# State-space, windowed-attention and mixture-of-experts layers over batched sequences

A Trainium2 kernel in raw Bass, and a series of changes to it. Each change is traced through the code, then its result is given.

The kernel runs blocks of phases; most phases pair an expert feed-forward network of 32 chunks with side streams for a state-space layer, attention, layer norms and routing. On every compute engine `interleave` issues chunk `c` and then the side-stream pieces whose slot has come, the smallest slot first; PE runs integer slots in the middle of its chunk. The gate and mix matmuls rotate through three `pg` banks numbered by `ring`, the up matmuls through two `pu` banks, and the streams through two `side_ps` banks handed out in PE's order, each use waiting for the use two back to be freed. Activations pass through the three-slot `h_b`, are split into high and low float32r parts, and feed the down matmul four chunks later. Explicit semaphores order all engines, and each block ends with a barrier and a semaphore clear.

## The inputs

The reference program's inputs, by name, type and shape:

~~~text
L0_attn_a_x: float32 [8, 512, 128]
L0_attn_a_W_in: float32 [128, 128]
L0_attn_a_Kx: float32 [64, 1, 3]
L0_attn_a_Kz: float32 [64, 1, 3]
L0_attn_a_W_xproj: float32 [24, 64]
L0_attn_a_W_dt: float32 [64, 8]
L0_attn_a_b_dt: float32 [64]
L0_attn_a_A_log: float32 [64, 8]
L0_attn_a_D: float32 [64]
L0_attn_a_W_out: float32 [128, 128]
L0_attn_b_Wq: float32 [128, 128]
L0_attn_b_bq: float32 [128]
L0_attn_b_Wk: float32 [128, 128]
L0_attn_b_bk: float32 [128]
L0_attn_b_Wv: float32 [128, 128]
L0_attn_b_bv: float32 [128]
L0_attn_b_Wo: float32 [128, 128]
L0_attn_b_bo: float32 [128]
L0_ffn_w_router: float32 [128, 8]
L0_ffn_w_gating: float32 [128, 8]
L0_ffn_w_gate: float32 [8, 128, 512]
L0_ffn_w_up: float32 [8, 128, 512]
L0_ffn_w_down: float32 [8, 512, 128]
~~~

## The kernel

This version passes the check below. Parts that the changes do not touch are left out, as marked.

~~~python
import contextlib
import numpy as np
import concourse.bass as bass
from concourse import mybir
from concourse.alu_op_type import AluOpType as ALU
F32 = mybir.dt.float32
F32R = mybir.dt.float32r
ACT = mybir.ActivationFunctionType
AX = mybir.AxisListType.X
B, L, D = 8, 512, 128
P = 128
TT = L // P
INNER, DSTATE, DTRANK = 64, 8, 8
KT = INNER * DSTATE // P
HEADS, HD = 16, 8
CHUNK, LEFT = 10, 25
QT = 100
NQT = -(-L // QT)
KW = QT + LEFT + 1
E, F = 8, 512
NCH = E * F // P
CPE = F // P
LAG = 4
HH_SSM, HH_ATT = (0, 2), (0, 1, 2, 3)
FORM_ATT = "tanh"
HEAD_ATT = 28
EPS = 1e-5
NEG = -1e30
_COLS = {}
DBG = {}
def _layout():
    at = 0
# ... lines 33 to 42 left out
NPACK = _layout()
NRAW = _COLS["w_in"][0]
def build(nc, x_d, pack_d, wg_d, wu_d, wd_d, out_d):
    ctx = contextlib.ExitStack()
    with ctx:
        def sb(name, shape, dt=F32):
            return ctx.enter_context(nc.sbuf_tensor(name, shape, dt))
        def sem(name):
            s = ctx.enter_context(nc.semaphore(name))
            sems.append(s)
            return s
        sems = []
        pack = sb("pack", [P, NPACK - NRAW])
        def pk(name):
            at, n = _COLS[name]
            return pack[:, at - NRAW:at - NRAW + n] if at >= NRAW else raw[:, at:at + n]
# ... lines 59 to 101 left out
        NU = 8 * KW
# ... lines 103 to 113 left out
        XW = L + 2
# ... lines 115 to 120 left out
        pg = [ctx.enter_context(nc.psum_tensor(f"pg{i}", [P, L], F32)) for i in range(3)]
        pu = [ctx.enter_context(nc.psum_tensor(f"pu{i}", [P, L], F32)) for i in range(2)]
        pd = ctx.enter_context(nc.psum_tensor("pd", [P, L], F32))
        side_ps = [ctx.enter_context(nc.psum_tensor(f"ps{i}", [P, L], F32)) for i in range(2)]
# ... lines 125 to 145 left out
            def __init__(self, eng, s):
                self.eng, self.s, self.n = eng, s, 0
            def count(self, ins):
                self.n += 1
                ins.then_inc(self.s, 1)
            def wait(self):
                self.eng.wait_ge(self.s, self.n)
            def __call__(self, ins):
                self.count(ins)
                self.wait()
        class Banks:
            def __init__(self):
                self.n = {}
                self.sf = {}; self.sr = {}
            def take(self, pe, name):
                u = self.n[name] = len(self.n)
                self.sf[u] = DBG.get("pe")
                if u >= 2:
                    pe.wait_ge(bank_free[u % 2], u // 2)
                return side_ps[u % 2]
            def ps(self, name):
                return side_ps[self.n[name] % 2]
            def fill(self, ins, name):
                ins.then_inc(bank_full[self.n[name] % 2], 1)
            def wait(self, eng, name):
                u = self.n[name]
                eng.wait_ge(bank_full[u % 2], u // 2 + 1)
            def free(self, ins, name):
                self.sr[self.n[name]] = DBG.get("cur")
                ins.then_inc(bank_free[self.n[name] % 2], 1)
            def wait_free(self, eng, name):
                u = self.n[name]
                eng.wait_ge(bank_free[u % 2], u // 2 + 1)
        def split3(out, w, x_parts, first=True, last=True):
            nc.tensor.matmul(out, w[0], x_parts[0], start=first, stop=False)
            nc.tensor.matmul(out, w[0], x_parts[1], start=False, stop=False)
            return nc.tensor.matmul(out, w[1], x_parts[0], start=False, stop=last)
        def pairs(rows_d):
            return rows_d.rearrange("(i r) l d -> i r l d", r=2)
        def rows(x):
            return x[:, :, :].rearrange("p t d -> p (t d)")
# ... lines 187 to 190 left out
        def norm_dve(dve, link, kind, k, x, xn):
# ... lines 192 to 199 left out
            for t in range(TT):
                nc.vector.tensor_scalar(xn[:, t, :], x[:, t, :], mv[:, t, 0:1], rstd[:, t:t + 1],
                                        ALU.subtract, ALU.mult).then_inc(out, 1)
        def norm_pool(pool, link, kind, k):
            stats, rstd_done, _ = ln_sems[kind]
# ... lines 205 to 207 left out
        def norm_pe(pe, b, kind, k, name, xn):
            ps = b.take(pe, name)
            pe.wait_ge(ln_sems[kind][2], TT * (k + 1))
            for t in range(TT):
                last = nc.tensor.transpose(ps[:, t * P:(t + 1) * P], xn[:, t, :], ident)
            b.fill(last, name)
        class Finish:
            @staticmethod
            def programs():
                return dict(pe=Finish.pe, dve=Finish.dve)
            @staticmethod
            def pe(pe, link, b, ph, k):
                yield ph.o
                name = (ph, "fin")
                ps = b.take(pe, name)
                if not ph.first:
                    pe.wait_ge(ffn_ready, ph.m)
                for t in range(TT):
                    last = nc.tensor.transpose(ps[:, t * P:(t + 1) * P], ffn_out[:, t * P:(t + 1) * P], ident)
                b.fill(last, name)
# ... lines 228 to 234 left out
        class Head:
            @staticmethod
            def programs():
                return dict(pe=Head.pe, act=Head.act, dve=Head.dve, pool=Head.pool)
            @staticmethod
            def at(ph):
                return ph.t_head
            @staticmethod
            def pe(pe, link, b, ph, k):
                t0, slot = ph.t_head, ph.slot
                yield t0 + 2
                norm_pe(pe, b, "ffn_ln", k, (ph, "ln2"), xn_arena)
                yield t0 + 4
                name = (ph, "route")
                ps = b.take(pe, name)
                pe.wait_ge(fx_f32, k + 1)
                for t in range(TT):
                    last = nc.tensor.matmul(ps[:, t * 2 * E:(t + 1) * 2 * E], fx[slot][:, t * P:(t + 1) * P],
                                            pk("w_route"), start=True, stop=True)
                b.fill(last, name)
                yield t0 + 7
                name = (ph, "mixT")
                ps = b.take(pe, name)
                pe.wait_ge(mix_ready, k + 1)
                for t in range(TT):
                    last = nc.tensor.transpose(ps[0:2 * E, t * P:(t + 1) * P], cwhl[:, t, :], ident)
                b.fill(last, name)
            @staticmethod
            def act(act, link, b, ph, k):
# ... lines 264 to 266 left out
                ps = b.ps((ph, "ln2"))
                nc.scalar.copy(fx[slot][:, :], ps[:, :]).then_inc(fx_f32, 1)
                nc.scalar.copy(fxh[slot][:, :], ps[:, :]).then_inc(fx_hi, 1)
                yield t0 + 5
                b.wait_free(act, (ph, "route"))
# ... lines 272 to 310 left out
            def pool(pool, link, b, ph, k):
                yield ph.t_head
                norm_pool(pool, link, "ffn_ln", k)
        class Ssm:
            @staticmethod
            def programs():
                return dict(pe=Ssm.pe, act=Ssm.act, dve=Ssm.dve, pool=Ssm.pool)
            @staticmethod
            def pe(pe, link, b, ph, k0):
                yield 2
                norm_pe(pe, b, "ssm_ln", k0, (ph, "ln1"), xn_arena)
                yield 4
                ps = b.take(pe, (ph, "win"))
                b.wait_free(pe, (ph, "ln1"))
                b.fill(nc.tensor.matmul(ps[:, :], pk("w_in"), sxT, start=True, stop=True), (ph, "win"))
                yield 8
                pe.wait_ge(xs_done, k0 + 1)
                ps = b.take(pe, (ph, "dt"))
                for v in range(2):
                    last = nc.tensor.matmul(ps[:, :], wdt[v][:, :], xs, start=v == 0, stop=v == 1)
                b.fill(last, (ph, "dt"))
                for k in range(KT):
                    for w, name in ((0, (ph, "b", k)), (DSTATE, (ph, "c", k))):
                        yield 8 + 3 * k + (w > 0)
                        ps = b.take(pe, name)
                        for v in range(2):
                            last = nc.tensor.matmul(ps[:, :],
                                                    wbc[v][:, w + 2 * k:w + 2 * k + 2, :].rearrange("p a b -> p (a b)"),
                                                    xs, start=v == 0, stop=v == 1)
                        b.fill(last, name)
                yield 23
                ps = b.take(pe, (ph, "proj"))
                pe.wait_ge(y_done, KT * (k0 + 1))
                for t in range(TT):
                    out = ps[:, t * P:(t + 1) * P]
                    nc.tensor.matmul(out, tot[:, t * P:(t + 1) * P], pk("w_out_y"), start=True, stop=False)
                    last = nc.tensor.matmul(out, zb[0:INNER, t * P:(t + 1) * P], pk("w_out_z")[0:INNER, :],
                                            start=False, stop=True)
                b.fill(last, (ph, "proj"))
            @staticmethod
            def act(act, link, b, ph, k0):
                yield 3
                b.wait(act, (ph, "ln1"))
                b.free(nc.scalar.copy(sxT, b.ps((ph, "ln1"))[:, :]), (ph, "ln1"))
                yield 6
                b.wait_free(act, (ph, "win"))
                nc.scalar.activation(xb2[0:INNER, :], cv[0:INNER, :], ACT.Silu).then_inc(silu_x, 1)
                nc.scalar.activation(xb2[INNER:P, :], cv[0:INNER, :], ACT.Silu).then_inc(silu_x, 1)
                act.wait_ge(silu_x, 3 * k0 + 2)
                nc.scalar.activation(xsm, xb2, ACT.Copy, scale=pk("lo_ssm")).then_inc(xs_m, 1)
                yield 7
                nc.scalar.activation(zb[0:INNER, :], cv[INNER:P, :], ACT.Silu).then_inc(silu_x, 1)
                for k in range(KT):
                    yield 9 + 3 * k
                    if k >= 1:
                        act.wait_ge(scan_done, KT * k0 + k)
                    b.wait(act, (ph, "b", k))
                    b.free(nc.scalar.activation(btile, b.ps((ph, "b", k))[:, :], ACT.Tanh), (ph, "b", k))
# ... lines 369 to 387 left out
            def dve(dve, link, b, ph, k0):
# ... lines 389 to 407 left out
                dve.wait_ge(dt_soft, k0 + 1)
                nc.vector.tensor_scalar(delta, delta, 1e-4, 1.0, ALU.max, ALU.min).then_inc(delta_done, 1)
                for k in range(KT):
                    yield 11 + 3 * k
# ... lines 412 to 415 left out
                    link(nc.vector.scalar_tensor_tensor(btile, d, 1.0, btile, ALU.subtract, ALU.mult))
                    nc.vector.tensor_tensor_scan(d, d, btile, 0.0, ALU.mult, ALU.add).then_inc(scan_done, 1)
                    if k == 0:
                        yield 13
                        dve.wait_ge(y_part, k0 + 1)
                        nc.vector.scalar_tensor_tensor(tot, xb2, pk("d_skip"), ctile[:, 0, :], ALU.mult,
                                                       ALU.add).then_inc(y_done, 1)
                yield 23
                b.wait(dve, (ph, "proj"))
# ... lines 425 to 429 left out
            def pool(pool, link, b, ph, k0):
                yield 0
                norm_pool(pool, link, "ssm_ln", k0)
                for k in range(KT):
                    yield 10 + 3 * k
                    b.wait_free(pool, (ph, "b", k))
                    nc.gpsimd.tensor_tensor(btile, btile, xb2, ALU.mult).then_inc(bx_done, 1)
                    yield 12 + 3 * k
                    b.wait_free(pool, (ph, "c", k))
                    pool.wait_ge(scan_done, KT * k0 + k + 1)
                    c = ctile[:, k % 2, :]
                    if k == 0:
                        nc.gpsimd.tensor_tensor(c, c, dec[:, 0, :], ALU.mult).then_inc(y_part, 1)
                    else:
                        link(nc.gpsimd.tensor_tensor(c, c, dec[:, k % 2, :], ALU.mult))
                        pool.wait_ge(y_done, KT * k0 + k)
                        nc.gpsimd.tensor_tensor(tot, tot, c, ALU.add).then_inc(y_done, 1)
        class Pre:
            @staticmethod
            def programs():
                return dict(pe=Pre.pe, act=Pre.act, dve=Pre.dve, pool=Pre.pool)
            @staticmethod
            def pe(pe, link, b, ph, k):
                t0 = ph.t_pre
                yield t0 + 2
                norm_pe(pe, b, "att_ln", k, (ph, "ln3"), xn_out)
                for g in range(4):
                    yield t0 + 5 + g
                    if g == 0:
                        b.wait_free(pe, (ph, "ln3"))
                    for w, name in ((wq, (ph, "q", g)), (wk, (ph, "k", g))):
                        ps = b.take(pe, name)
                        wa = [w[v][:, g, :, :, :].rearrange("p a b c -> p (a b c)") for v in range(2)]
                        b.fill(split3(ps[:, :], wa, (axh[:, 0:L], axl[:, 0:L])), name)
            @staticmethod
            def act(act, link, b, ph, k):
                t0 = ph.t_pre
                yield t0 + 3
                b.wait(act, (ph, "ln3"))
                nc.scalar.copy(axh[:, 0:L], b.ps((ph, "ln3"))[:, :]).then_inc(x_hi, 1)
                for g in range(4):
                    yield t0 + 5 + g
                    for j, v in enumerate("qk"):
                        b.wait(act, (ph, v, g))
                        dst = q3[:, g, :] if v == "q" else k3[:, g, 0:L]
                        nc.scalar.activation(dst, b.ps((ph, v, g))[:, :], ACT.Identity,
                                             bias=bq_lo[:, 4 * j + g:4 * j + g + 1], scale=pk("lo_" + v)).then_inc(q_lo_m, 1)
            @staticmethod
            def dve(dve, link, b, ph, k):
# ... lines 479 to 481 left out
                    yield t0 + s
                yield t0 + 4
                dve.wait_ge(x_hi, k + 1)
                b.free(nc.vector.tensor_tensor(axl[:, 0:L], b.ps((ph, "ln3"))[:, :], axh[:, 0:L].bitcast(F32),
                                               ALU.subtract), (ph, "ln3"))
                for g in range(4):
                    yield t0 + 5 + g
                    for j, v in enumerate("qk"):
                        dve.wait_ge(q_lo_m, 8 * k + 2 * g + j + 1)
                        dst = q3[:, g, :] if v == "q" else k3[:, g, 0:L]
                        b.free(nc.vector.scalar_tensor_tensor(dst, b.ps((ph, v, g))[:, :], pk("b_" + v)[:, g:g + 1],
                                                              dst.bitcast(F32), ALU.add, ALU.subtract), (ph, v, g))
            @staticmethod
# ... lines 495 to 497 left out
        UNITS = [(i, p) for i in range(NQT) for p in range(2)]
        NUNIT = len(UNITS)
        def size(i):
            nq = min(QT, L - i * QT)
            left = LEFT if i else 0
            return nq, nq + left, i * QT - left, LEFT - left
        class Att:
            @staticmethod
            def programs():
                return dict(pe=Att.pe, act=Att.act, dve=Att.dve, pool=Att.pool)
            @staticmethod
            def at(ph, n):
                return ph.t_att + 1 + (n * PACE[0]) // PACE[1]
            @staticmethod
            def end(ph):
                return Att.at(ph, NUNIT - 1) + 3
            @staticmethod
            def pe(pe, link, b, ph, k):
                at = lambda n: Att.at(ph, n)
                for half_v in range(2):
                    yield ph.t_att
                    name = (ph, "v", half_v)
# ... lines 520 to 529 left out
                def scores(n):
                    i, p = UNITS[n]
                    nq, nk, k0, _ = size(i)
                    nke = nk + nk % 2
                    for rr in range(2):
                        r, name = 2 * p + rr, (ph, "s", n, rr)
                        ps = b.take(pe, name)
                        for g in range(4):
                            last = nc.tensor.matmul(ps[0:nq, g * KW:g * KW + nke],
                                                    q3[32 * r:32 * r + 32, g, i * QT:i * QT + nq],
                                                    k3[32 * r:32 * r + 32, g, k0:k0 + nke], start=True, stop=True)
                        b.fill(last, name)
# ... lines 542 to 546 left out
                for n in range(NUNIT):
                    i, p = UNITS[n]
                    nq, nk, _, _ = size(i)
                    if n + 1 < NUNIT:
                        yield at(n + 1)
                        scores(n + 1)
                    yield at(n) + 3
                    pe.wait_ge(s_exp, NUNIT * k + n + 1)
                    for rr in range(2):
                        name = (ph, "t", n, rr)
                        ps = b.take(pe, name)
                        for g in range(4):
                            last = nc.tensor.transpose(ps[0:nk, g * QT:g * QT + nq], s_u[n % 2][0:nq, rr, g, 0:nk],
                                                       ident[0:nq, 0:nq])
                        b.fill(last, name)
                    yield at(n) + 3.5
                    name = (ph, "o", n)
                    ps = b.take(pe, name)
                    b.wait_free(pe, (ph, "t", n, 0))
                    b.wait_free(pe, (ph, "t", n, 1))
                    if n == 0:
                        b.wait_free(pe, (ph, "v", 1))
# ... lines 569 to 575 left out
                ps = b.take(pe, (ph, "attT"))
                b.wait_free(pe, (ph, "o", NUNIT - 1))
                for i in range(NQT):
                    nq = size(i)[0]
# ... lines 580 to 588 left out
            @staticmethod
            def act(act, link, b, ph, k):
                at = lambda n: Att.at(ph, n)
                for n in range(NUNIT):
                    i, p = UNITS[n]
                    nq, nk, _, _ = size(i)
                    yield at(n) + 2
                    act.wait_ge(s_sub, NUNIT * k + n + 1)
                    u = s_u[n % 2][0:nq, :, :, 0:nk]
                    nc.scalar.activation(u, u, ACT.Exp, scale=float(HD) ** -0.5).then_inc(s_exp, 1)
                    yield at(n) + 3
                    if n >= 1:
                        b.wait(act, (ph, "o", n - 1))
                    for rr in range(2):
                        name = (ph, "t", n, rr)
                        b.wait(act, name)
                        ps = b.ps(name)[0:nk, 0:4 * QT].rearrange("p (g q) -> p g q", g=4)[:, :, 0:nq]
# ... lines 606 to 610 left out
            def dve(dve, link, b, ph, k):
# ... lines 612 to 614 left out
                for half_v in range(2):
                    b.wait(dve, (ph, "v", half_v))
                    lo, hi = 4 * half_v, min(NQT, 4 * half_v + 4)
                    for i in range(lo, hi):
# ... lines 619 to 625 left out
                        else:
                            link.count(ins)
                def masked(n):
                    i, p = UNITS[n]
                    nq, nk, _, m0 = size(i)
                    mask = pk("mask")[:, m0:m0 + nk]
                    if n >= 2:
                        b.wait(dve, (ph, "t", n - 2, 1))
                    for rr in range(2):
                        name = (ph, "s", n, rr)
                        b.wait(dve, name)
                        ps = b.ps(name)[0:nq, 0:4 * KW].rearrange("p (g k) -> p g k", g=4)[:, :, 0:nk]
                        b.free(nc.vector.tensor_tensor(s_u[n % 2][0:nq, rr, :, 0:nk], ps,
                                                       mask[0:nq, :].unsqueeze(1).broadcast_to([nq, 4, nk]), ALU.add),
                               name)
                    b.wait_free(dve, (ph, "s", n, 0))
                    b.wait_free(dve, (ph, "s", n, 1))
                    if n >= 1:
                        dve.wait_ge(s_sub, NUNIT * k + n)
                    nc.vector.reduce_max(smax[0:nq, :, :], s_u[n % 2][0:nq, :, :, 0:nk], AX).then_inc(s_max, 1)
                def normalised(n):
                    i, p = UNITS[n]
                    nq = size(i)[0]
                    name = (ph, "o", n)
                    b.wait(dve, name)
                    ps = b.ps(name)[0:nq, 0:72].rearrange("p (r g e) -> p r g e", r=2, g=4)
                    link(nc.vector.reciprocal(rinv[0:nq, :, :], ps[:, :, :, HD]))
                    b.free(nc.vector.tensor_tensor(
                        att[0:nq, i, :].rearrange("p (g r e) -> p r g e", g=4, r=4)[:, 2 * p:2 * p + 2, :, :],
                        ps[:, :, :, 0:HD], rinv[0:nq, :, :].unsqueeze(3).broadcast_to([nq, 2, 4, HD]), ALU.mult), name)
                yield at(0)
                masked(0)
                for n in range(NUNIT):
                    if n + 1 < NUNIT:
                        yield at(n + 1)
                        masked(n + 1)
                    yield at(n) + 3.5
                    normalised(n)
                yield Att.end(ph) + 2
                b.wait(dve, (ph, "proj"))
                dve.wait_ge(x2_bias, k + 1)
                if ph.store is not None:
                    dve.wait_ge(stored, 16 * ph.store_n)
                b.free(nc.vector.tensor_tensor(rows(ph.x_out), b.ps((ph, "proj"))[:, :], rows(x2), ALU.add), (ph, "proj"))
                b.wait_free(dve, (ph, "proj"))
            @staticmethod
            def pool(pool, link, b, ph, k):
                yield ph.t_att
                if ph.pre:
                    pool.wait_ge(ln_sems["att_ln"][2], TT * ph.pre_n)
                nc.gpsimd.tensor_tensor(x2[:, :, :], x2[:, :, :], pk("b_o").unsqueeze(1).broadcast_to([P, TT, D]),
                                        ALU.add).then_inc(x2_bias, 1)
                for n in range(NUNIT):
                    i, p = UNITS[n]
                    nq, nk, _, _ = size(i)
                    yield Att.at(ph, n)
                    pool.wait_ge(s_max, NUNIT * k + n + 1)
                    for rr in range(2):
                        u = s_u[n % 2][0:nq, rr, :, 0:nk]
                        ins = nc.gpsimd.tensor_tensor(u, u, smax[0:nq, rr, :].unsqueeze(2).broadcast_to([nq, 4, nk]),
                                                      ALU.subtract)
                        if rr == 0:
                            link(ins)
                        else:
                            ins.then_inc(s_sub, 1)
        PACE = (2, 1)
        class Phase:
            def __init__(self, main=None, fin=None, ssm=False, pre=False, att=False, slot=0, x_out=None,
                         load=None, store=None, form="silu", hh_act=(), t_pre=0, t_att=0, t_head=0):
                self.main, self.fin, self.ssm, self.pre, self.att = main, fin, ssm, pre, att
                self.slot, self.x_out, self.load, self.store = slot, x_out, load, store
                self.form, self.hh_act = form, hh_act
                self.t_pre, self.t_att, self.t_head = t_pre, t_att, t_head
            def stages(self):
                out = []
                for on, cls, k in ((self.fin, Finish, 0), (self.ssm, Ssm, self.ssm_n), (self.pre, Pre, self.pre_n - 1),
                                   (self.att, Att, self.att_n), (self.x_out is not None, Head, self.head_n)):
                    if on:
                        out.append((cls, k))
                return out
        def run_block(phases, setup=False):
# ... lines 707 to 721 left out
            NC = NCH * len(mains)
# ... lines 723 to 729 left out
            uses = {v: k for k, v in ring.items()}
            def of(c):
                return phases[c // NCH]
            def hh_eng(c):
                return "act" if c % 4 in of(c).hh_act else "dve"
            def hh_count(c):
                return sum(hh_eng(x) == hh_eng(c) for x in range(c + 1))
            def reads(c):
                n = sum(of(x).form == of(c).form for x in range(c + 1))
                return (gate_done, c + 1) if of(c).form == "silu" else (gated, n)
            def w_part(j, v):
                return (wg, wu, wd)[j // E][v][:, CPE * (j % E):CPE * (j % E + 1), :].rearrange("p a b -> p (a b)")
            def interleave(engine, eng, link, steps):
                streams = []
                def place(ph, slot):
                    return NCH * ph.m + (min(slot, NCH - 1) if ph.m < len(phases) - 1 else slot)
                for ph in phases:
                    for cls, k in ph.stages():
                        if engine in cls.programs():
                            gen = cls.programs()[engine](eng, link, b, ph, k)
                            streams.append([place(ph, next(gen)), ph, gen])
                def run(c):
                    DBG["cur"] = c; DBG[engine] = c
                    while streams:
                        first = min(streams, key=lambda s: s[0])
                        if first[0] > c:
                            return
                        slot = next(first[2], None)
                        if slot is None:
                            streams.remove(first)
                        else:
                            first[0] = max(first[0], place(first[1], slot))
                for c, step in enumerate(steps):
                    rest = step()
                    for _ in rest or ():
                        run(c)
                    run(c + 0.5)
                run(10 ** 6)
            with nc.Block() as block:
                @block.tensor
                def _(pe):
                    def gate_bank(use):
                        n = ring[use]
                        if n >= 3:
                            kind, x = uses[n - 3]
                            if kind == "g":
                                pe.wait_ge(*reads(x))
                            else:
                                pe.wait_ge(xe_done, x + 1)
                        return pg[n % 3]
                    def mix(e):
                        main = of(CPE * e).main
                        ps = gate_bank(("mix", e))
                        if e % E == 0 and e > 0:
                            b.wait_free(pe, (phases[e // E - 1], "mixT"))
                        nc.tensor.matmul(ps[:, :], sel[32 * main:32 * main + 2 * E, e % E:e % E + 1].broadcast_to([2 * E, P]),
                                         cwT[main], start=True, stop=True).then_inc(mix_full, 1)
                    def chunk(c):
                        if c < NC:
                            main = of(c).main
                            if c % NCH == 0 and c:
                                b.wait_free(pe, (phases[c // NCH - 1], "ln2"))
                            ps = gate_bank(("g", c))
                            split3(ps[:, :], [w[:, c % NCH, :] for w in wg], (fxh[main][:, :], fxl[main][:, :])).then_inc(g_full, 1)
                        for e in (c // CPE, c // CPE + 1):
                            if ("mix", e) in ring and ((c == CPE * e and e % E == 0) or (c == CPE * e - 2 and e % E)):
                                mix(e)
                        d = c - 1
                        if 0 <= d < NC:
                            e = d // CPE
                            if d >= 2:
                                pe.wait_ge(h_done, d - 1)
                            if d % CPE == 0:
                                pe.wait_ge(xel_done, e + 1)
                            split3(pu[d % 2][:, :], [w[:, d % NCH, :] for w in wu],
                                   (xeh[:, e % 2, :], xel[:, e % 2, :])).then_inc(u_full, 1)
                        yield
                        d = c - LAG
                        if 0 <= d < NC:
                            if d % NCH == 0 and d:
                                pe.wait_ge(ffn_ready, d // NCH)
                            pe.wait_ge(hl_done, d + 1)
                            split3(pd[:, :], [w[:, d % NCH, :] for w in wd], (hh_b[:, d % 3, :], hl_b[:, d % 3, :]),
                                   first=d % NCH == 0, last=d % NCH == NCH - 1).then_inc(down_done, 1)
                    if setup:
                        pe.wait_ge(packed, 32)
                        nc.tensor.matmul(pg[0][:, 0:P], pk("w_dtx")[0:DTRANK, :], pk("w_dt")[0:DTRANK, :],
                                         start=True, stop=True).then_inc(wdt_full, 1)
                        pe.wait_ge(w_small, 1)
                    interleave("pe", pe, None, [lambda c=c: chunk(c) for c in range(steps_n)])
                @block.sync
                def _(sp):
                    if setup:
                        sp.dma_start(raw, pack_d[:, 0:NRAW]).then_inc(packed, 16)
                        sp.dma_start(pack[:, :], pack_d[:, NRAW:NPACK]).then_inc(packed, 16)
                    for m, ph in enumerate(phases):
                        if ph.load is not None:
                            src = pairs(x_d)[ph.load[0]][ph.load[1]].rearrange("(t p) d -> p t d", p=P)
                            if m:
                                b.wait(sp, (phases[m - 1], "proj"))
                            sp.dma_start(x_raw, src).then_inc(raw_loaded, 16)
                            if ph.fin:
                                b.wait_free(sp, (ph, "fin"))
                            sp.dma_start(ph.x_out[:, :, :], src).then_inc(res_loaded, 16)
                        if setup:
                            for j in range(3 * E):
                                if j >= 3:
                                    sp.wait_ge(w_lo, j - 2)
                                dst, src = h_b[:, j % 3, :], (wg_d, wu_d, wd_d)[j // E][j % E]
                                if j >= 2 * E:
                                    src = src.rearrange("(c p) h -> p c h", p=P)
                                    dst = dst.rearrange("p (c h) -> p c h", h=P)
                                sp.dma_start(dst, src).then_inc(w_loaded[j % 3], 16)
                        if ph.store is not None:
                            b.wait_free(sp, (ph, "fin"))
                            sp.dma_start(pairs(out_d)[ph.store[0]][ph.store[1]].rearrange("(t p) d -> p t d", p=P), ph.fin[1][:, :, :]).then_inc(stored, 16)
                    if counts["store"]:
                        sp.wait_ge(stored, 16 * counts["store"])
                @block.scalar
                def _(act):
                    link = Chain(act, act_step)
                    def chunk(c):
                        if (c - LAG) % NCH == 0 and c >= NCH:
                            out_of(c // NCH - 1)
                        if c < NC:
                            act.wait_ge(g_full, c + 1)
                            if c >= 3:
                                act.wait_ge(hl_done, c - 2)
                            ps = pg[ring[("g", c)] % 3]
                            if of(c).form == "silu":
                                nc.scalar.activation(h_b[:, c % 3, :], ps[:, :], ACT.Silu).then_inc(gate_done, 1)
                            else:
                                nc.scalar.activation(h_b[:, c % 3, :], ps[:, :], ACT.Tanh, scale=0.5).then_inc(gate_done, 1)
                        if c % CPE == (3 if c % NCH != 0 else 0) and (c + 1) % NCH and c < NC or c < NC and c % NCH == 0:
                            e = c // CPE if c % NCH == 0 else c // CPE + 1
                            act.wait_ge(xe_done, e + 1)
                            if e >= 2:
                                act.wait_ge(u_full, CPE * (e - 1))
                            nc.scalar.copy(xeh[:, e % 2, :], xe[:, :]).then_inc(xeh_done, 1)
                        d = c - 2
                        if 0 <= d < NC and hh_eng(d) == "act":
                            act.wait_ge(h_done, d + 1)
                            if d >= 3:
                                act.wait_ge(down_done, d - 2)
                            nc.scalar.copy(hh_b[:, d % 3, :], h_b[:, d % 3, :]).then_inc(hh_done["act"], 1)
                    def out_of(m):
                        act.wait_ge(down_done, NCH * (m + 1))
                        if phases[m].fin:
                            b.wait(act, (phases[m], "fin"))
                        scale = 1.0 if phases[m].form == "silu" else 0.5
                        nc.scalar.mul(ffn_out[:, :], pd[:, :], scale).then_inc(ffn_ready, 1)
                    def split_w(j):
                        act.wait_ge(w_loaded[j % 3], 16 * (j // 3 + 1))
                        nc.scalar.copy(w_part(j, 0), h_b[:, j % 3, :]).then_inc(w_hi, 1)
                    if setup:
                        act.wait_ge(w_prep, 1)
                        link(nc.scalar.activation(neg_a[:, :], neg_a[:, :], ACT.Exp, scale=-1.0))
                        nc.scalar.activation(neg_a[:, :], neg_a[:, :], ACT.Ln, bias=1.0).then_inc(w_prep, 1)
                    steps = [lambda j=j: split_w(j) for j in range(3 * E)] if setup else [lambda c=c: chunk(c) for c in range(steps_n)]
                    interleave("act", act, link, steps)
                @block.vector
                def _(dve):
                    link = Chain(dve, dve_step)
                    def expert_in(e):
                        dve.wait_ge(mix_full, e + 1)
                        if e >= 1:
                            dve.wait_ge(xel_done, e)
                        nc.vector.tensor_tensor(xe[:, :], pg[ring[("mix", e)] % 3][:, :], fx[of(CPE * e).main][:, :],
                                                ALU.mult).then_inc(xe_done, 1)
                    def chunk(c):
                        d = c - 1
                        if 0 <= d < NC:
                            h = h_b[:, d % 3, :]
                            dve.wait_ge(gate_done, d + 1)
                            if of(d).form == "tanh":
                                nc.vector.scalar_tensor_tensor(h, h, 1.0, pg[ring[("g", d)] % 3][:, :], ALU.add,
                                                               ALU.mult).then_inc(gated, 1)
                                dve.wait_ge(*reads(d))
                            dve.wait_ge(u_full, d + 1)
                            nc.vector.tensor_tensor(h, pu[d % 2][:, :], h, ALU.mult).then_inc(h_done, 1)
                        for e in (c // CPE, c // CPE + 1):
                            if ("mix", e) in ring and ((c == CPE * e and e % E == 0) or (c == CPE * e - 2 and e % E)):
                                expert_in(e)
                        d = c - 2
                        if 0 <= d < NC and hh_eng(d) == "dve":
                            dve.wait_ge(h_done, d + 1)
                            if d >= 3:
                                dve.wait_ge(down_done, d - 2)
                            nc.vector.tensor_copy(hh_b[:, d % 3, :], h_b[:, d % 3, :]).then_inc(hh_done["dve"], 1)
                    def split_w(j):
                        dve.wait_ge(w_hi, j + 1)
                        nc.vector.tensor_tensor(w_part(j, 1), h_b[:, j % 3, :], w_part(j, 0).bitcast(F32),
                                                ALU.subtract).then_inc(w_lo, 1)
                    def small_weights():
# ... lines 924 to 943 left out
                        link(nc.vector.scalar_tensor_tensor(neg_a[:, :], pk("a_log"), 0.0, neg_a[:, :], ALU.max, ALU.add))
                        nc.vector.tensor_scalar(neg_a[:, :], neg_a[:, :], -1.0, -1e-4, ALU.mult, ALU.add).then_inc(w_small, 1)
                        dve.wait_ge(w_small, 1)
                    if setup:
# ... lines 948 to 951 left out
                def _(pool):
                    link = Chain(pool, pool_step)
                    def chunk(c):
                        if c % CPE == 3 and (c + 1) % NCH and c < NC or c < NC and c % NCH == 0:
                            e = c // CPE if c % NCH == 0 else c // CPE + 1
                            pool.wait_ge(xeh_done, e + 1)
                            nc.gpsimd.tensor_tensor(xel[:, e % 2, :], xe[:, :], xeh[:, e % 2, :].bitcast(F32),
                                                    ALU.subtract).then_inc(xel_done, 1)
                        d = c - 2
                        if 0 <= d < NC:
                            pool.wait_ge(hh_done[hh_eng(d)], hh_count(d))
                            nc.gpsimd.tensor_tensor(hl_b[:, d % 3, :], h_b[:, d % 3, :], hh_b[:, d % 3, :].bitcast(F32),
                                                    ALU.subtract).then_inc(hl_done, 1)
                    if setup:
                        link(nc.gpsimd.memset(half[:, :], -0.5))
                        for buf in (axh[:, L:XW], axl[:, L:XW], k3[:, :, L:XW]):
                            link(nc.gpsimd.memset(buf.bitcast(F32), 0.0))
                    interleave("pool", pool, link, [lambda c=c: chunk(c) for c in range(steps_n)])
            for name, u in b.n.items():
                if u >= 2 and b.sr[u - 2] is not None and b.sr[u - 2] > b.sf[u]:
                    print("BANK", name[1:], "at", b.sf[u], "old read at", b.sr[u - 2], [n[1:] for n, v in b.n.items() if v == u - 2])
            nc.all_engine_barrier()
            nums = sorted(s.num for s in sems)
            nc.gpsimd.sem_clear(range(nums[0], nums[-1] + 1))
            nc.all_engine_barrier()
        T_SSM, T_ATT = dict(t_head=24), dict(t_att=0, t_head=HEAD_ATT)
        def ssm_phase(load):
            return Phase(main=0, fin=(x1, x2), ssm=True, pre=True, slot=1, x_out=x1, load=load, t_pre=16,
                         hh_act=HH_SSM, **T_SSM)
        def att_phase(store):
            return Phase(main=1, fin=(x3, x3), att=True, slot=0, x_out=x3, store=store, hh_act=HH_ATT, form=FORM_ATT,
                         **T_ATT)
        run_block([Phase(ssm=True, slot=0, x_out=x2, load=(0, 0), **T_SSM)], setup=True)
        run_block([Phase(main=0, ssm=True, slot=1, x_out=x1, load=(0, 1), hh_act=HH_SSM, **T_SSM),
                   Phase(main=1, fin=(x2, x2), pre=True, att=True, slot=0, x_out=x3, t_pre=6, t_att=15, t_head=HEAD_ATT + 15,
                         hh_act=HH_ATT, form=FORM_ATT)])
        with nc.Fori(0, B // 2 - 1) as j:
            run_block([ssm_phase((j + 1, 0)), att_phase((j, 0)), ssm_phase((j + 1, 1)), att_phase((j, 1))])
        run_block([Phase(main=0, fin=(x1, x2), pre=True, att=True, slot=1, x_out=x1, t_pre=1, t_att=10, t_head=HEAD_ATT + 10,
                         hh_act=HH_ATT, form=FORM_ATT),
                   Phase(main=1, fin=(x3, x3), store=(B // 2 - 1, 0))])
        run_block([Phase(fin=(x1, x1), store=(B // 2 - 1, 1))])
def _pack(w):
    out = np.zeros((P, NPACK), np.float32)
    def put(name, a):
# ... lines 997 to 1032 left out
def kernel(**inputs):
# ... lines 1034 to 1039 left out
    aps = [nc.dram_tensor("in_" + n, a.shape, F32, kind="ExternalInput").ap() for n, a in arrays.items()]
    out = nc.dram_tensor("out", (B, L, D), F32, kind="ExternalOutput").ap()
# ... lines 1042 to 1045 left out
~~~

## The check

Each version is built for the chip and then run in the instruction-level simulator with its race detector on. The run must end, and the outputs must be finite and agree with the reference within bounds. A version can fail by a data race (a PSUM bank conflict among them), a semaphore race, a deadlock, NaN or inf, wrong values, a read of memory that it has not written, or a refusal by the build. The simulator fills memory that was never written with NaN and refuses most reads of bytes that still belong to an earlier tile.

## Change 1, to the kernel above

~~~diff
--- before.py
+++ after.py
@@ -754,6 +754,7 @@
                         first = min(streams, key=lambda s: s[0])
                         if first[0] > c:
                             return
+                        DBG["cur"] = first[0]; DBG[engine] = first[0]
                         slot = next(first[2], None)
                         if slot is None:
                             streams.remove(first)
@@ -897,14 +898,15 @@
                         nc.vector.tensor_tensor(xe[:, :], pg[ring[("mix", e)] % 3][:, :], fx[of(CPE * e).main][:, :],
                                                 ALU.mult).then_inc(xe_done, 1)
                     def chunk(c):
+                        if c < NC and of(c).form == "tanh":
+                            h = h_b[:, c % 3, :]
+                            dve.wait_ge(gate_done, c + 1)
+                            nc.vector.scalar_tensor_tensor(h, h, 1.0, pg[ring[("g", c)] % 3][:, :], ALU.add,
+                                                           ALU.mult).then_inc(gated, 1)
                         d = c - 1
                         if 0 <= d < NC:
                             h = h_b[:, d % 3, :]
-                            dve.wait_ge(gate_done, d + 1)
-                            if of(d).form == "tanh":
-                                nc.vector.scalar_tensor_tensor(h, h, 1.0, pg[ring[("g", d)] % 3][:, :], ALU.add,
-                                                               ALU.mult).then_inc(gated, 1)
-                                dve.wait_ge(*reads(d))
+                            dve.wait_ge(*reads(d))
                             dve.wait_ge(u_full, d + 1)
                             nc.vector.tensor_tensor(h, pu[d % 2][:, :], h, ALU.mult).then_inc(h_done, 1)
                         for e in (c // CPE, c // CPE + 1):
~~~

The change moves the vector engine's tanh gating step from the chunk after the gate matmul into the same chunk, makes the later multiply wait on `reads(d)`, and updates a debug record. Two things are to be checked: whether `gate_done` can reach `c + 1` without work the vector engine issues after that wait, and whether `reads(d)` orders the multiply on `h_b[:, d % 3, :]` after its gating.

`gate_done` rises once per chunk, at the scalar engine's activation into `h_b[:, c % 3, :]`, which waits for `g_full` at `c + 1` and `hl_done` at `c - 2`. PE issues the gate matmul early in its chunk `c`. `gate_bank` waits for the use three back, and a chunk takes at most two `pg` banks, so that use belongs to chunk `c - 2` or earlier. `hl_done` at `c - 2` covers chunk `c - 3`, whose `h_done` comes from vector chunk `c - 2`. Streams ahead of chunk `c` have slots up to `c - 0.5`, and the vector engine issues its own of those before this wait. Nothing behind the wait is needed.

For a tanh chunk `reads(d)` is `(gated, n)`, with `n` the tanh chunks in `0..d`. `gated` rises once per tanh chunk, in order: in the loop, chunk 32 gives 1 and chunk 96 gives 33. For silu it is `(gate_done, d + 1)`. The Trainium skill's VectorE page says same-engine read-after-write needs a semaphore; this wait supplies it. Gating `c` writes slot `c % 3`, the multiply uses `(c - 1) % 3`.

Verdict: it passes the check.

Result: the version passed the check.

## Change 2, to the kernel above

~~~diff
--- before.py
+++ after.py
@@ -742,7 +742,8 @@
             def interleave(engine, eng, link, steps):
                 streams = []
                 def place(ph, slot):
-                    return NCH * ph.m + (min(slot, NCH - 1) if ph.m < len(phases) - 1 else slot)
+                    slot, late = slot if isinstance(slot, tuple) else (slot, 0)
+                    return NCH * ph.m + (min(slot, NCH - 1 + late) if ph.m < len(phases) - 1 else slot)
                 for ph in phases:
                     for cls, k in ph.stages():
                         if engine in cls.programs():
@@ -754,6 +755,7 @@
                         first = min(streams, key=lambda s: s[0])
                         if first[0] > c:
                             return
+                        DBG["cur"] = first[0]; DBG[engine] = first[0]
                         slot = next(first[2], None)
                         if slot is None:
                             streams.remove(first)
@@ -791,9 +793,8 @@
                                 b.wait_free(pe, (phases[c // NCH - 1], "ln2"))
                             ps = gate_bank(("g", c))
                             split3(ps[:, :], [w[:, c % NCH, :] for w in wg], (fxh[main][:, :], fxl[main][:, :])).then_inc(g_full, 1)
-                        for e in (c // CPE, c // CPE + 1):
-                            if ("mix", e) in ring and ((c == CPE * e and e % E == 0) or (c == CPE * e - 2 and e % E)):
-                                mix(e)
+                            if c % CPE == 2 and (c + 2) % NCH:
+                                mix(c // CPE + 1)
                         d = c - 1
                         if 0 <= d < NC:
                             e = d // CPE
@@ -804,6 +805,8 @@
                             split3(pu[d % 2][:, :], [w[:, d % NCH, :] for w in wu],
                                    (xeh[:, e % 2, :], xel[:, e % 2, :])).then_inc(u_full, 1)
                         yield
+                        if c < NC and c % NCH == 0:
+                            mix(c // CPE)
                         d = c - LAG
                         if 0 <= d < NC:
                             if d % NCH == 0 and d:
@@ -848,6 +851,11 @@
                 @block.scalar
                 def _(act):
                     link = Chain(act, act_step)
+                    def expert_hi(e):
+                        act.wait_ge(xe_done, e + 1)
+                        if e >= 2:
+                            act.wait_ge(u_full, CPE * (e - 1))
+                        nc.scalar.copy(xeh[:, e % 2, :], xe[:, :]).then_inc(xeh_done, 1)
                     def chunk(c):
                         if (c - LAG) % NCH == 0 and c >= NCH:
                             out_of(c // NCH - 1)
~~~

The change issues each phase's first `mix` after the PE streams of that slot instead of before them, rewrites the condition for the other mixes, and adds an unused `expert_hi` and a `late` slot option. Two things are to be checked: whether PE streams at slot `c` can finish without work queued behind `expert_in` on other engines, and whether PE takes the `pg` banks in the order `ring` records.

`expert_in` for a phase's first expert sits in vector chunk `c = 32m` and waits for `mix_full`, so vector streams of that slot now follow PE's. Ssm's PE slots start at 2, Pre's at `t_pre + 2`, Head's at `t_head + 2`; `Finish` waits for `ffn_ready`, raised in scalar chunk `32m + 4`, except in a first phase, where at slot 0 its bank would be the block's first and free. Att starts at slot 0 in `att_phase`, with the halves `(ph, "v", 0)` and `(ph, "v", 1)`. Two halves meet two `side_ps` banks, so each waits for a use of the previous phase, never for the other half's drain. `place` clamps that phase's streams to slot 31, ahead of chunk `32m` on every engine. Units follow from `Att.at`, at least 1, after the mix. The up matmul now ahead of the mix needs `h_done` at `32m - 2`, from vector chunk `32m - 2`.

`c % CPE == 2 and (c + 2) % NCH` is `c == CPE * e - 2 and e % E` rewritten. The takes stay g0, mix0, g1, g2, mix1, g3: the work moved past uses `pu` and `side_ps`, and `gate_bank` still indexes by `ring[use]`.

Verdict: it passes the check.

Result: the version passed the check.

## Change 3, to the kernel above

~~~diff
--- before.py
+++ after.py
@@ -510,7 +510,7 @@
                 return ph.t_att + 1 + (n * PACE[0]) // PACE[1]
             @staticmethod
             def end(ph):
-                return Att.at(ph, NUNIT - 1) + 3
+                return Att.at(ph, NUNIT - 1) + 4
             @staticmethod
             def pe(pe, link, b, ph, k):
                 at = lambda n: Att.at(ph, n)
@@ -653,14 +653,12 @@
                     b.free(nc.vector.tensor_tensor(
                         att[0:nq, i, :].rearrange("p (g r e) -> p r g e", g=4, r=4)[:, 2 * p:2 * p + 2, :, :],
                         ps[:, :, :, 0:HD], rinv[0:nq, :, :].unsqueeze(3).broadcast_to([nq, 2, 4, HD]), ALU.mult), name)
-                yield at(0)
-                masked(0)
-                for n in range(NUNIT):
-                    if n + 1 < NUNIT:
-                        yield at(n + 1)
-                        masked(n + 1)
-                    yield at(n) + 3.5
-                    normalised(n)
+                for n in range(NUNIT + 2):
+                    yield at(n)
+                    if n >= 2:
+                        normalised(n - 2)
+                    if n < NUNIT:
+                        masked(n)
                 yield Att.end(ph) + 2
                 b.wait(dve, (ph, "proj"))
                 dve.wait_ge(x2_bias, k + 1)
@@ -754,6 +752,7 @@
                         first = min(streams, key=lambda s: s[0])
                         if first[0] > c:
                             return
+                        DBG["cur"] = first[0]; DBG[engine] = first[0]
                         slot = next(first[2], None)
                         if slot is None:
                             streams.remove(first)
~~~

The change rewrites the vector engine's attention loop so that `normalised(n - 2)` and `masked(n)` share slot `at(n)`, and makes `Att.end` one slot later. Two things are to be checked: whether the `o` bank that `scores` waits to reuse is freed without needing later PE work, and whether `Head` reads `ph.x_out` only after the vector engine's write at `Att.end(ph) + 2`.

PE takes side banks as two `s` for unit n+1, two `t` for n, `o` for n, then two `s` for n+2, so the second `s` of n+2 waits for `o` of n. The vector order is still `masked(0)`, `masked(1)`, `normalised(0)`, `masked(2)`. `normalised(n)` at `at(n + 2)` needs `o`, issued at `at(n) + 3.5`, and a vector chunk whose `u_full` PE raises before that slot's streams. The bank is freed without later PE work.

`Att.at(ph, 11)` is `t_att + 23`, so `Att.end` becomes `t_att + 27` and the write of `rows(ph.x_out)` lands at `t_att + 29`. The literals for `t_head` still give `t_att + 28`. In the second `run_block`, the first with `x_out=x3`, the write sits at slot 44 and Head at 43, where `norm_pool` starts.

`run` picks the smallest slot, so the vector engine issues Head's norm over `x3` before the add that fills it. Its queue is strict FIFO, so no wait can bring the write forward. The norm reads `x3` before anything has written it, which would corrupt a chip's result too.

Verdict: it reads memory that it has not written, or goes out of bounds.

Result: the version read memory that it had not written, or went out of bounds.

~~~text
RuntimeError: Attempt to read data for sbuf tensor x3 (id: 29) accessed memory that's uninitialized
~~~
